# A change to a kernel

A Trainium2 kernel in Tile for eight cores. Each change is traced through the code before it is run; then its result is given, and at the end why.

## The inputs

From the reference program:

~~~python
kernel_name = 'mk_xattn_seq_d1_seqx_r8_237627'
_drawn_inputs = setup_float32
def setup_float32(seed: int=0):
    np.random.seed(seed)
    _w = jnp.asarray
    def _rec_inputs():
        import jax
        import jax.numpy as jnp
        _rk = jax.random.key(0)
        x = -0.0002928 + 1 * jax.random.normal(jax.random.fold_in(_rk, 1), (64, 64, 256), jnp.float32)
        _lenS = 64 - jax.random.randint(jax.random.fold_in(_rk, 7), (64,), 0, max(1, 64 // 4) + 1, jnp.int32)
        _lenS2 = 64 - jax.random.randint(jax.random.fold_in(_rk, 8), (64,), 0, max(1, 64 // 4) + 1, jnp.int32)
        _ctx_2048P = jax.random.normal(jax.random.fold_in(_rk, 11), (64, 16, 256), jnp.float32)
        _ctx_2048c = jax.random.dirichlet(jax.random.fold_in(_rk, 511), 0.3 * jnp.ones((16,), jnp.float32), (64, 64))
        _ctx_2048t = jnp.einsum('bsk,bkd->bsd', _ctx_2048c, _ctx_2048P)
        _ctx_2048t = _ctx_2048t * jax.lax.rsqrt(jnp.mean(jnp.square(_ctx_2048t)) + 1e-12) * 0.953939
        ctx_2048 = -1.39393e-06 + 0.999914 * (_ctx_2048t + 0.3 * jax.random.normal(jax.random.fold_in(_rk, 611), (64, 64, 256), jnp.float32))
        return (x, ctx_2048)
    x, ctx_2048 = _rec_inputs()
    def _L0_xattn_setup():
        import jax, jax.numpy as jnp
        import numpy as np
        N, C, S, S2, H, CTX = (4, 64, 256, 256, 8, 64)
        EPS = 1e-05
        key = jax.random.key(0)
        ks = jax.random.split(key, 6)
        sd = lambda fan: 1.0 / np.sqrt(fan)
        return {'input': jax.random.normal(ks[0], (N, C, S), jnp.float32), 'context': jax.random.normal(ks[1], (N, CTX, S2), jnp.float32), 'gamma': jnp.ones((C,), jnp.float32), 'beta': jnp.zeros((C,), jnp.float32), 'Wq': jax.random.normal(ks[2], (C * H, C), jnp.float32) * sd(C), 'bq': jnp.zeros((C * H,), jnp.float32), 'Wkv': jax.random.normal(ks[3], (C * H * 2, CTX), jnp.float32) * sd(CTX), 'bkv': jnp.zeros((C * H * 2,), jnp.float32), 'Wo': jax.random.normal(ks[4], (C, C * H), jnp.float32) * sd(C * H), 'bo': jnp.zeros((C,), jnp.float32)}
    _L0_xattn_all = _L0_xattn_setup()
    _L0_xattn_in = {k: v for k, v in _L0_xattn_all.items() if k in ('gamma', 'beta', 'Wq', 'bq', 'Wkv', 'bkv', 'Wo', 'bo')}
    del _L0_xattn_all
    return {'x': x, 'ctx_2048': ctx_2048, 'L0_xattn_gamma': _L0_xattn_in['gamma'], 'L0_xattn_beta': _L0_xattn_in['beta'], 'L0_xattn_Wq': _L0_xattn_in['Wq'], 'L0_xattn_bq': _L0_xattn_in['bq'], 'L0_xattn_Wkv': _L0_xattn_in['Wkv'], 'L0_xattn_bkv': _L0_xattn_in['bkv'], 'L0_xattn_Wo': _L0_xattn_in['Wo'], 'L0_xattn_bo': _L0_xattn_in['bo']}
def setup_float32(seed=0):
    import zlib
    import numpy as np
    out = dict(_drawn_inputs(seed))
    spreads = {'L0_xattn_gamma': (1.0, 0.2),
     'L0_xattn_beta': (0.0, 0.1),
     'L0_xattn_bq': (0.0, 0.1),
     'L0_xattn_bkv': (0.0, 0.1),
     'L0_xattn_bo': (0.0, 0.1)}
    factors = {}
    for name, (base, spread) in spreads.items():
        noise = np.random.default_rng([zlib.crc32(name.encode()), seed]).standard_normal(out[name].shape)
        drawn = base * np.exp(spread * noise) if base else spread * noise
        out[name] = jnp.asarray(drawn.astype(out[name].dtype))
    for name, factor in factors.items():
        out[name] = (out[name] * factor).astype(out[name].dtype)
    return out
def setup_inputs():
    return {k: jnp.asarray(v).astype(jnp.bfloat16) for k, v in setup_float32(0).items()}
~~~

## The kernel

This version passes the check below.

~~~python
from contextlib import ExitStack
from concourse import bass, mybir
BF16 = mybir.dt.bfloat16
F32 = mybir.dt.float32
ALU = mybir.AluOpType
ACTF = mybir.ActivationFunctionType
ENG = mybir.EngineType
CORES = ("core_a", "core_b", "hbm")
def input_shard_spec():
    return {"x": (CORES, None, None), "ctx_2048": (CORES, None, None)}
def col2(v):
    a = v[:]
    return bass.AP(tensor=a.tensor, offset=a.offset, ap=[[0, 2], [1, 64], [1, 1]])
def kernel(tc, ins, outs):
    nc = tc.nc
    x, ctx = ins["x"], ins["ctx_2048"]
    gamma, beta = ins["L0_xattn_gamma"], ins["L0_xattn_beta"]
    wq, bq = ins["L0_xattn_Wq"], ins["L0_xattn_bq"]
    wkv, bkv = ins["L0_xattn_Wkv"], ins["L0_xattn_bkv"]
    wo, bo = ins["L0_xattn_Wo"], ins["L0_xattn_bo"]
    out = outs[0]
    with ExitStack() as es:
        const = es.enter_context(tc.sbuf_pool(name="const", bufs=1))
        work = es.enter_context(tc.sbuf_pool(name="work", bufs=3))
        ps_s = es.enter_context(tc.psum_pool(name="ps_s", bufs=2))
        ps_z = es.enter_context(tc.psum_pool(name="ps_z", bufs=1))
        ps_b = es.enter_context(tc.psum_pool(name="ps_b", bufs=1))
        es.enter_context(tc.manual_schedule(engines={ENG.PE, ENG.DVE, ENG.Activation, ENG.SP, ENG.Pool}))
        x_sb = const.tile([128, 4, 256], BF16, name="x_sb")
        nc.sync.dma_start(out=x_sb[:, 0, :], in_=x[0:2].rearrange("t c s -> (t c) s"))
        nc.sync.dma_start(out=x_sb[:, 1:4, :], in_=x[2:8].rearrange("(j t) c s -> (t c) j s", t=2))
        wq_sb = const.tile([128, 4, 64], BF16, name="wq_sb")
        nc.sync.dma_start(out=wq_sb[:], in_=wq[:, :].rearrange("(h p) c -> p h c", p=128))
        wk_sb = const.tile([128, 4, 64], BF16, name="wk_sb")
        nc.sync.dma_start(out=wk_sb[:], in_=wkv[0:512, :].rearrange("(h p) c -> p h c", p=128))
        gb_sb = const.tile([128, 2], BF16, name="gb_sb")
        nc.sync.dma_start(out=gb_sb[:, 0:1], in_=col2(gamma))
        ctxd = const.tile([128, 8, 256], BF16, name="ctxd")
        for dup in range(2):
            nc.sync.dma_start(out=ctxd[64 * dup : 64 * dup + 64, 0:2], in_=ctx[0:2].rearrange("b d s -> d b s"))
        for dup in range(2):
            nc.sync.dma_start(out=ctxd[64 * dup : 64 * dup + 64, 2:8], in_=ctx[2:8].rearrange("b d s -> d b s"))
        wv_sb = const.tile([128, 4, 64], BF16, name="wv_sb")
        nc.sync.dma_start(out=wv_sb[:], in_=wkv[512:1024, :].rearrange("(h p) c -> p h c", p=128))
        wo_sb = const.tile([64, 512], BF16, name="wo_sb")
        nc.sync.dma_start(out=wo_sb[:], in_=wo[:, :])
        bq_sb = const.tile([128, 4], BF16, name="bq_sb")
        beta_sb = const.tile([128, 64], BF16, name="beta_sb")
        nc.gpsimd.dma_start(out=beta_sb[:], in_=bass.AP(tensor=beta[:].tensor, offset=beta[:].offset, ap=[[0, 128], [1, 64]]))
        nc.gpsimd.dma_start(out=bq_sb[:], in_=bq[:].rearrange("(h p) -> p h", p=128))
        bv_sb = const.tile([128, 4], BF16, name="bv_sb")
        nc.sync.dma_start(out=bv_sb[:], in_=bkv[512:1024].rearrange("(h p) -> p h", p=128))
        nc.sync.dma_start(out=gb_sb[:, 1:2], in_=col2(bo))
        one = const.tile([128, 1], F32, name="one")
        nc.vector.memset(one[:, 0:1], 1.0)
        half = const.tile([128, 3], F32, name="half")
        nc.gpsimd.memset(half[:], -0.5)
        junk = const.tile([128, 256], BF16, name="junk")
        nc.scalar.activation(out=junk[:, 0:1], in_=one[:, 0:1], func=ACTF.Exp)
        warm = const.tile([128, 512], BF16, name="warm")
        nc.vector.memset(warm[:], 1.0)
        blk = const.tile([128, 3, 128], F32, name="blk")
        nc.vector.memset(blk[:], 0.0)
        nc.vector.memset(blk[0:64, 0, :], 1.0 / 16384)
        nc.vector.memset(blk[64:128, 1, :], 1.0 / 16384)
        nc.vector.memset(blk[0:64, 2, 0:64], 1.0 / 16384)
        nc.vector.memset(blk[64:128, 2, 64:128], 1.0 / 16384)
        a_sb = [const.tile([128, 2, 2, 128], BF16, name=f"a_sb{hq}") for hq in range(2)]
        nc.gpsimd.memset(a_sb[0][:], 0.0)
        nc.gpsimd.memset(a_sb[1][:], 0.0)
        ident = const.tile([128, 128], BF16, name="ident")
        nc.gpsimd.memset(ident[:], 1.0)
        nc.gpsimd.affine_select(
            out=ident[:], in_=ident[:], pattern=[[-1, 128]], compare_op=ALU.is_equal,
            fill=0.0, base=0, channel_multiplier=1,
        )
        ctxT = const.tile([128, 8, 2, 65], BF16, name="ctxT")
        nc.gpsimd.memset(ctxT[:, :, :, 64:65], 1.0)
        w_ps = ps_s.tile([128, 2, 512], F32, name="s_ps")
        small = w_ps[:, 1, 0:32]
        a_ps = ps_z.tile([128, 2, 512], F32, name="z_ps")
        pair = ps_b.tile([128, 2, 512], F32, name="pair")
        bank = [pair[:, i, :] for i in range(2)]
        def spin(n, w=512):
            for _ in range(n):
                nc.tensor.matmul(bank[1][:, 0:w], lhsT=warm[:, 0:128], rhs=warm[:, 0:w], start=True, stop=True)
        st = const.tile([128, 4, 2], F32, name="st")
        sm = const.tile([128, 5, 2], F32, name="sm")
        m2 = const.tile([128, 5], F32, name="m2")
        nv = const.tile([128, 5], F32, name="nv")
        rs = const.tile([128, 5], F32, name="rs")
        nm = const.tile([128, 5], F32, name="nm")
        gbf = const.tile([128, 2], F32, name="gbf")
        qb_t = const.tile([128, 4, 64], F32, name="qb_t")
        qb_f = const.tile([128, 4], F32, name="qb_f")
        qb_b = const.tile([128, 4], BF16, name="qb_b")
        gs = [[const.tile([128, 2, 2, 256], BF16, name=f"g{j}_{hq}") for hq in range(2)] for j in range(4)]
        nb = const.tile([128, 2, 4], F32, name="nb")
        us = const.tile([128, 8], F32, name="us")
        xn = const.tile([128, 4, 256], BF16, name="xn")
        junk2 = const.tile([128, 256], BF16, name="junk2")
        def square(j):
            nc.scalar.activation(out=junk[:], in_=x_sb[:, j, :], func=ACTF.Square, accum_out=st[:, j, 1:2])
        def total(j):
            nc.vector.tensor_scalar(
                out=junk2[:], in0=x_sb[:, j, :], scalar1=1.0, scalar2=0.0, op0=ALU.mult, op1=ALU.add, accum_out=st[:, j, 0:1],
            )
        def fold(hp):
            for par in range(2):
                r = slice(64 * par, 64 * par + 64)
                for t in range(2):
                    nc.tensor.matmul(
                        a_ps[64 * t : 64 * t + 64, par, 64 * hp : 64 * hp + 64],
                        lhsT=wq_sb[r, hp, :], rhs=wk_sb[r, hp, :], start=True, stop=True,
                    )
        def fold_out(hq, t, eng):
            r = slice(64 * t, 64 * t + 64)
            dst = a_sb[hq][r, t].rearrange("p h (a d) -> p a h d", a=2)
            src = a_ps[r, :, 128 * hq : 128 * hq + 128].rearrange("p a (h d) -> p a h d", h=2)
            if eng is nc.scalar:
                nc.scalar.activation(out=dst, in_=src, func=ACTF.Identity, scale=gbf[r, 0:1])
            else:
                nc.vector.tensor_scalar(out=dst, in0=src, scalar1=gbf[r, 0:1], scalar2=None, op0=ALU.mult)
        def colsum(hq):
            for hi in range(2):
                c = 16 + 2 * hq + hi
                nc.tensor.matmul(small[:, c : c + 1], lhsT=a_sb[hq][:, 0, hi, :], rhs=warm[:, 0:1], start=True, stop=True)
        def first(t, hq, bk):
            for hi in range(2):
                nc.tensor.matmul(bank[bk][:, 256 * hi : 256 * hi + 256], lhsT=a_sb[hq][:, t, hi, :], rhs=x_sb[:, 0, :], start=True, stop=True)
        def first_out(t, hq, bk):
            nc.vector.scalar_tensor_tensor(
                out=gs[0][hq][:, t], in0=bank[bk].rearrange("p (h q) -> p h q", h=2), scalar=rs[:, t : t + 1],
                in1=nb[:, t, 2 * hq : 2 * hq + 2].unsqueeze(2).to_broadcast([128, 2, 256]), op0=ALU.mult, op1=ALU.add,
            )
        def moments(c):
            nc.vector.tensor_copy(out=sm[:, c, :], in_=small[:, 2 * c.start : 2 * c.stop].rearrange("p (i k) -> p i k", k=2))
            yield
            nc.vector.tensor_tensor(out=m2[:, c], in0=sm[:, c, 0], in1=sm[:, c, 0], op=ALU.mult)
            yield
            nc.vector.tensor_tensor(out=nv[:, c], in0=sm[:, c, 1], in1=m2[:, c], op=ALU.subtract)
            yield
            nc.vector.tensor_scalar(out=nv[:, c], in0=nv[:, c], scalar1=0.0, scalar2=1e-5, op0=ALU.max, op1=ALU.add)
            nc.gpsimd.tensor_tensor(out=rs[:, c], in0=nv[:, c], in1=half[:, 0 : c.stop - c.start], op=ALU.pow)
            yield
        def moments(c):
            nc.vector.tensor_copy(out=sm[:, c, :], in_=small[:, 2 * c.start : 2 * c.stop].rearrange("p (i k) -> p i k", k=2))
            yield
            nc.vector.tensor_tensor(out=m2[:, c], in0=sm[:, c, 0], in1=sm[:, c, 0], op=ALU.mult)
            yield
            nc.vector.tensor_tensor(out=nv[:, c], in0=sm[:, c, 1], in1=m2[:, c], op=ALU.subtract)
            yield
            nc.vector.tensor_scalar(out=nv[:, c], in0=nv[:, c], scalar1=0.0, scalar2=1e-5, op0=ALU.max, op1=ALU.add)
            nc.gpsimd.tensor_tensor(out=rs[:, c], in0=nv[:, c], in1=half[:, 0 : c.stop - c.start], op=ALU.pow)
            yield
        def context(b0, b1, c_ps):
            n = 2 * (b1 - b0)
            c_ps = c_ps[:, 0 : 64 * n].rearrange("p (i d) -> p i d", d=64)
            for i in range(n):
                b, kt = b0 + i // 2, i % 2
                nc.tensor.transpose(c_ps[:, i, :], ctxd[64:128, b, 128 * kt : 128 * kt + 128], ident[64:128, 64:128])
            nc.vector.tensor_copy(out=ctxT[:, b0:b1, :, 0:64], in_=c_ps.rearrange("p (b k) d -> p b k d", k=2))
        spin(5)
        for j in range(4):
            square(j)
        total(0)
        nc.gpsimd.tensor_tensor(out=qb_t[:], in0=wq_sb[:], in1=beta_sb[:].unsqueeze(1).to_broadcast([128, 4, 64]), op=ALU.mult)
        total(1)
        for t in range(2):
            nc.tensor.matmul(small[:, 2 * t : 2 * t + 2], lhsT=blk[:, t, :], rhs=st[:, 0, :], start=True, stop=True)
        spin(1)
        for hp in range(4):
            fold(hp)
        total(2)
        m = moments(slice(0, 2))
        next(m)
        total(3)
        next(m)
        nc.vector.tensor_reduce(out=qb_f[:], in_=qb_t[:], op=ALU.add, axis=mybir.AxisListType.X)
        next(m)
        nc.vector.tensor_tensor(out=qb_b[:], in0=qb_f[:], in1=bq_sb[:], op=ALU.add)
        nc.vector.tensor_copy(out=gbf[:, 0:1], in_=gb_sb[:, 0:1])
        next(m)
        fold_out(0, 0, nc.scalar)
        fold_out(1, 0, nc.scalar)
        fold_out(0, 1, nc.scalar)
        fold_out(1, 1, nc.scalar)
        nc.tensor.matmul(small[:, 4:10], lhsT=blk[:, 2, :], rhs=st[:, 1:4, :].rearrange("p a b -> p (a b)"), start=True, stop=True)
        for hp in range(4):
            for par in range(2):
                r = slice(64 * par, 64 * par + 64)
                nc.tensor.matmul(small[r, 12 + hp : 13 + hp], lhsT=wk_sb[r, hp, :], rhs=qb_b[r, hp : hp + 1], start=True, stop=True)
        colsum(0)
        first(0, 0, 0)
        m = moments(slice(2, 5))
        next(m)
        nc.vector.tensor_copy(out=us[:, 0:6], in_=small[:, 12:18])
        next(m)
        nc.vector.scalar_tensor_tensor(out=nm[:, 0:2], in0=sm[:, 0:2, 0], scalar=-1.0, in1=rs[:, 0:2], op0=ALU.mult, op1=ALU.mult)
        next(m)
        for t in range(2):
            nc.vector.scalar_tensor_tensor(
                out=nb[:, t, 0:2], in0=us[:, 4:6], scalar=nm[:, t : t + 1], in1=us[:, 0:2], op0=ALU.mult, op1=ALU.add,
            )
        next(m)
        first_out(0, 0, 0)
        colsum(1)
        first(0, 1, 1)
        c_ps = ps_z.tile([128, 2, 512], F32, name="z_ps")
        context(0, 2, c_ps[:, 0, :].bitcast(BF16))
        nc.vector.tensor_copy(out=us[:, 6:8], in_=small[:, 18:20])
        for t in range(2):
            nc.vector.scalar_tensor_tensor(
                out=nb[:, t, 2:4], in0=us[:, 6:8], scalar=nm[:, t : t + 1], in1=us[:, 2:4], op0=ALU.mult, op1=ALU.add,
            )
        first_out(0, 1, 1)
        nc.gpsimd.tensor_tensor(out=nm[:, 2:5], in0=sm[:, 2:5, 0], in1=rs[:, 2:5], op=ALU.mult)
        for j in range(1, 4):
            nc.gpsimd.tensor_scalar(
                out=xn[:, j, :], in0=x_sb[:, j, :], scalar1=rs[:, j + 1 : j + 2], scalar2=nm[:, j + 1 : j + 2],
                op0=ALU.mult, op1=ALU.subtract,
            )
        woT = const.tile([128, 4, 64], BF16, name="woT")
        bt_sb = const.tile([128, 4, 64], BF16, name="bt_sb")
        ob = const.tile([128, 1], F32, name="ob")
        turned = pair[:, 1, 256:512].bitcast(BF16)
        def out_weights():
            w = turned[:, 0:256].rearrange("p (h c) -> p h c", c=64)
            for hp in range(4):
                nc.tensor.transpose(w[:, hp, :], wo_sb[:, 128 * hp : 128 * hp + 128], ident[0:64, 0:64])
            nc.vector.tensor_copy(out=woT[:], in_=w)
        def out_fold():
            f = pair[:, 0, 256:512].rearrange("p (h c) -> p h c", c=64)
            for hp in range(4):
                for par in range(2):
                    r = slice(64 * par, 64 * par + 64)
                    nc.tensor.matmul(f[r, hp, :], lhsT=wv_sb[r, hp, :], rhs=woT[r, hp, :], start=True, stop=True)
            nc.vector.tensor_copy(out=bt_sb[:], in_=f)
            o = pair[:, 0, 256:257]
            for hp in range(4):
                for t in range(2):
                    nc.tensor.matmul(o[64 * t : 64 * t + 64, :], lhsT=woT[:, hp, :], rhs=bv_sb[:, hp : hp + 1], start=hp == 0, stop=hp == 3)
            nc.vector.tensor_copy(out=gbf[:, 1:2], in_=gb_sb[:, 1:2])
            nc.vector.tensor_tensor(out=ob[:], in0=o, in1=gbf[:, 1:2], op=ALU.add)
        res = [const.tile([128, 256], BF16, name=f"res{j}") for j in range(4)]
        every = [const.tile([128, 8, 256], BF16, name=f"every{j}") for j in range(4)]
        zt = [const.tile([128, 4, 256], BF16, name=f"zt{b}") for b in range(8)]
        p_t, z_t, zn_t = {}, {}, {}
        def scores(n):
            u, kt = n // 2, n % 2
            b, hq = u // 2, u % 2
            s_ps = ps_s.tile([128, 2, 512], F32, name="s_ps")
            for par in range(2):
                r = slice(64 * par, 64 * par + 64)
                nc.tensor.matmul(
                    s_ps[:, par, :], lhsT=ctxd[r, b, 128 * kt : 128 * kt + 128],
                    rhs=gs[b // 2][hq][r, b % 2].rearrange("p h q -> p (h q)"), start=True, stop=True,
                )
            p = p_t[n] = work.tile([128, 2, 2, 256], BF16, name="p", bufs=5)
            nc.scalar.activation(
                out=p[:].rearrange("p a h q -> p (a h q)"), in_=s_ps[:].rearrange("p a c -> p (a c)"), func=ACTF.Exp, scale=0.125,
            )
        z_ps, rc_t = {}, {}
        def values(u):
            b = u // 2
            z = z_ps[u] = ps_z.tile([128, 2, 512], F32, name="z_ps")
            for qt in range(2):
                for hi in range(2):
                    for par in range(2):
                        for kt in range(2):
                            c = 65 * (2 * hi + par)
                            nc.tensor.matmul(
                                z[:, qt, c : c + 65], lhsT=p_t[2 * u + kt][:, par, hi, 128 * qt : 128 * qt + 128],
                                rhs=ctxT[:, b, kt, :], start=kt == 0, stop=kt == 1,
                            )
            rc = rc_t[u] = work.tile([128, 2, 4], F32, name="rc")
            nc.vector.reciprocal(out=rc[:], in_=z[:, :, 0:260].rearrange("p t (h d) -> p t h d", d=65)[:, :, :, 64])
        def scale(u):
            zv = z_ps[u][:, :, 0:260].rearrange("p t (h d) -> p t h d", d=65)
            zn = zn_t[u] = work.tile([128, 2, 4, 64], BF16, name="zn")
            nc.vector.tensor_tensor(out=zn[:], in0=zv[:, :, :, 0:64], in1=rc_t[u][:].unsqueeze(3).to_broadcast([128, 2, 4, 64]), op=ALU.mult)
        def turn(u):
            b, hq = u // 2, u % 2
            t_ps = turned.rearrange("p (h q) -> p h q", h=2)
            for qt in range(2):
                for hi in range(2):
                    nc.tensor.transpose(
                        t_ps[:, hi, 128 * qt : 128 * qt + 128],
                        zn_t[u][:, qt, 2 * hi : 2 * hi + 2, :].rearrange("p a d -> p (a d)"), ident[:],
                    )
            nc.vector.tensor_copy(out=zt[b][:, 2 * hq : 2 * hq + 2, :], in_=t_ps)
        def project(j, hp):
            for t in range(2):
                r = slice(64 * t, 64 * t + 64)
                nc.tensor.matmul(bank[t][:, 0:256], lhsT=a_sb[hp // 2][r, t, hp % 2, :], rhs=xn[r, j, :], start=True, stop=True)
        def project_out(j, hp):
            nc.vector.tensor_scalar(out=gs[j][hp // 2][:, :, hp % 2, :], in0=pair[:, :, 0:256], scalar1=us[:, hp : hp + 1], scalar2=None, op0=ALU.add)
        o_v = out[:, :, :].rearrange("(r j t) c s -> j t c r s", r=8, t=2)
        def finish(j, ts=(0, 1)):
            f_ps = pair[:, 0, 256:512]
            for hp in range(4):
                for t in ts:
                    nc.tensor.matmul(f_ps[64 * t : 64 * t + 64, :], lhsT=bt_sb[:, hp, :], rhs=zt[2 * j + t][:, hp, :], start=hp == 0, stop=hp == 3)
            r = slice(64 * ts[0], 64 * ts[-1] + 64)
            nc.vector.scalar_tensor_tensor(out=res[j][r], in0=f_ps[r], scalar=ob[r], in1=x_sb[r, j, :], op0=ALU.add, op1=ALU.add)
        def send(j):
            inc = cc.remote_dma_broadcast_einops(every[j][:], res[j][:], remote_sem=cc.sems[j], repeat="R p f -> S p R f")
            cc.wait_inc(cc.sems[j], inc, acquire=[every[j][:]])
            nc.sync.dma_start(out=o_v[j, 0], in_=every[j][0:64])
            nc.sync.dma_start(out=o_v[j, 1], in_=every[j][64:128])
        with tc.collective(replica_groups=[list(range(8))], shared_outs=[e[:] for e in every], sems=4) as cc:
            scores(0)
            scores(1)
            first(1, 0, 0)
            first_out(1, 0, 0)
            first(1, 1, 1)
            first_out(1, 1, 1)
            scores(2)
            project(1, 0)
            project_out(1, 0)
            for u in range(16):
                if 2 * u + 3 < 32:
                    scores(2 * u + 3)
                values(u)
                scale(u)
                if u >= 1:
                    turn(u - 1)
                if u < 11:
                    project((u + 1) // 4 + 1, (u + 1) % 4)
                    project_out((u + 1) // 4 + 1, (u + 1) % 4)
                if u == 11:
                    out_weights()
                if u == 12:
                    out_fold()
                if u in (12, 13, 14):
                    finish(u - 12)
                    send(u - 12)
                if 2 * u + 4 < 32:
                    scores(2 * u + 4)
                if u == 1:
                    context(2, 4, turned)
                if u == 2:
                    context(4, 8, turned)
            turn(15)
            finish(3)
            send(3)
~~~

## The check

Each version is built for the chip and then run in the instruction-level simulator with its race detector on. The run must end, and the outputs must be finite and agree with the reference within bounds. A version can fail by a data race, a semaphore race, a deadlock, NaN or inf, wrong values, a read of memory that it has not written, or a refusal by the build. The simulator fills memory that was never written with NaN and refuses most reads of bytes that still belong to an earlier tile. Tile gives a tile its slot at its first write; tiles of one tag take their slots in the order in which the code first writes them, while other ready work may be reordered; a deadlock over slots is found when the kernel is built. The race detector takes semaphore waits and drains, with what follows from them, as order. Queue order serves between TensorE's matmuls and transposes, except in the row-tile case below; on another engine it does not order a compute instruction's write after an earlier compute instruction's read, whatever the distance. It also counts as data races, when nothing orders them, two engines on one PSUM bank and 32-partition quadrant, reads included; two matmuls from different row tiles of one tiling mode into one bank and quadrant; and two Pool instructions in which different Q7 cores both read or both write the same 16 partitions, the cores being counted from each operand's start partition. A wait on an engine's compute instruction covers its earlier compute instructions. Most reads of SBUF or PSUM bytes last written under another tensor's name are refused, padding included.

## Change 1, to the kernel above

~~~diff
--- before.py
+++ after.py
@@ -24,17 +24,16 @@
         work = es.enter_context(tc.sbuf_pool(name="work", bufs=3))
         ps_s = es.enter_context(tc.psum_pool(name="ps_s", bufs=2))
         ps_z = es.enter_context(tc.psum_pool(name="ps_z", bufs=1))
-        ps_b = es.enter_context(tc.psum_pool(name="ps_b", bufs=1))
         es.enter_context(tc.manual_schedule(engines={ENG.PE, ENG.DVE, ENG.Activation, ENG.SP, ENG.Pool}))
         x_sb = const.tile([128, 4, 256], BF16, name="x_sb")
         nc.sync.dma_start(out=x_sb[:, 0, :], in_=x[0:2].rearrange("t c s -> (t c) s"))
-        nc.sync.dma_start(out=x_sb[:, 1:4, :], in_=x[2:8].rearrange("(j t) c s -> (t c) j s", t=2))
         wq_sb = const.tile([128, 4, 64], BF16, name="wq_sb")
         nc.sync.dma_start(out=wq_sb[:], in_=wq[:, :].rearrange("(h p) c -> p h c", p=128))
         wk_sb = const.tile([128, 4, 64], BF16, name="wk_sb")
         nc.sync.dma_start(out=wk_sb[:], in_=wkv[0:512, :].rearrange("(h p) c -> p h c", p=128))
         gb_sb = const.tile([128, 2], BF16, name="gb_sb")
         nc.sync.dma_start(out=gb_sb[:, 0:1], in_=col2(gamma))
+        nc.sync.dma_start(out=x_sb[:, 1:4, :], in_=x[2:8].rearrange("(j t) c s -> (t c) j s", t=2))
         ctxd = const.tile([128, 8, 256], BF16, name="ctxd")
         for dup in range(2):
             nc.sync.dma_start(out=ctxd[64 * dup : 64 * dup + 64, 0:2], in_=ctx[0:2].rearrange("b d s -> d b s"))
@@ -78,9 +77,10 @@
         nc.gpsimd.memset(ctxT[:, :, :, 64:65], 1.0)
         w_ps = ps_s.tile([128, 2, 512], F32, name="s_ps")
         small = w_ps[:, 1, 0:32]
-        a_ps = ps_z.tile([128, 2, 512], F32, name="z_ps")
-        pair = ps_b.tile([128, 2, 512], F32, name="pair")
-        bank = [pair[:, i, :] for i in range(2)]
+        early = ExitStack()
+        ps_e = early.enter_context(tc.psum_pool(name="ps_e", bufs=1))
+        bank = [ps_e.tile([128, 512], F32, name=f"bank{i}") for i in range(2)]
+        a_ps = [ps_z.tile([128, 2, 512], F32, name="z_ps"), ps_s.tile([128, 2, 512], F32, name="s_ps")]
         def spin(n, w=512):
             for _ in range(n):
                 nc.tensor.matmul(bank[1][:, 0:w], lhsT=warm[:, 0:128], rhs=warm[:, 0:w], start=True, stop=True)
@@ -110,27 +110,27 @@
                 r = slice(64 * par, 64 * par + 64)
                 for t in range(2):
                     nc.tensor.matmul(
-                        a_ps[64 * t : 64 * t + 64, par, 64 * hp : 64 * hp + 64],
+                        a_ps[hp // 2][64 * t : 64 * t + 64, par, 64 * (hp % 2) : 64 * (hp % 2) + 64],
                         lhsT=wq_sb[r, hp, :], rhs=wk_sb[r, hp, :], start=True, stop=True,
                     )
         def fold_out(hq, t, eng):
             r = slice(64 * t, 64 * t + 64)
             dst = a_sb[hq][r, t].rearrange("p h (a d) -> p a h d", a=2)
-            src = a_ps[r, :, 128 * hq : 128 * hq + 128].rearrange("p a (h d) -> p a h d", h=2)
+            src = a_ps[hq][r, :, 0:128].rearrange("p a (h d) -> p a h d", h=2)
             if eng is nc.scalar:
-                nc.scalar.activation(out=dst, in_=src, func=ACTF.Identity, scale=gbf[r, 0:1])
+                nc.scalar.activation(out=dst, in_=src, func=ACTF.Identity, scale=gb_sb[r, 0:1])
             else:
-                nc.vector.tensor_scalar(out=dst, in0=src, scalar1=gbf[r, 0:1], scalar2=None, op0=ALU.mult)
+                nc.vector.tensor_scalar(out=dst, in0=src, scalar1=gb_sb[r, 0:1], scalar2=None, op0=ALU.mult)
         def colsum(hq):
             for hi in range(2):
                 c = 16 + 2 * hq + hi
                 nc.tensor.matmul(small[:, c : c + 1], lhsT=a_sb[hq][:, 0, hi, :], rhs=warm[:, 0:1], start=True, stop=True)
-        def first(t, hq, bk):
+        def first(t, hq, dst):
             for hi in range(2):
-                nc.tensor.matmul(bank[bk][:, 256 * hi : 256 * hi + 256], lhsT=a_sb[hq][:, t, hi, :], rhs=x_sb[:, 0, :], start=True, stop=True)
-        def first_out(t, hq, bk):
+                nc.tensor.matmul(dst[:, 256 * hi : 256 * hi + 256], lhsT=a_sb[hq][:, t, hi, :], rhs=x_sb[:, 0, :], start=True, stop=True)
+        def first_out(t, hq, src):
             nc.vector.scalar_tensor_tensor(
-                out=gs[0][hq][:, t], in0=bank[bk].rearrange("p (h q) -> p h q", h=2), scalar=rs[:, t : t + 1],
+                out=gs[0][hq][:, t], in0=src.rearrange("p (h q) -> p h q", h=2), scalar=rs[:, t : t + 1],
                 in1=nb[:, t, 2 * hq : 2 * hq + 2].unsqueeze(2).to_broadcast([128, 2, 256]), op0=ALU.mult, op1=ALU.add,
             )
         def moments(c):
@@ -161,59 +161,57 @@
                 nc.tensor.transpose(c_ps[:, i, :], ctxd[64:128, b, 128 * kt : 128 * kt + 128], ident[64:128, 64:128])
             nc.vector.tensor_copy(out=ctxT[:, b0:b1, :, 0:64], in_=c_ps.rearrange("p (b k) d -> p b k d", k=2))
         spin(5)
-        for j in range(4):
-            square(j)
+        square(0)
         total(0)
         nc.gpsimd.tensor_tensor(out=qb_t[:], in0=wq_sb[:], in1=beta_sb[:].unsqueeze(1).to_broadcast([128, 4, 64]), op=ALU.mult)
-        total(1)
         for t in range(2):
             nc.tensor.matmul(small[:, 2 * t : 2 * t + 2], lhsT=blk[:, t, :], rhs=st[:, 0, :], start=True, stop=True)
-        spin(1)
+        m = moments(slice(0, 2))
+        next(m)
         for hp in range(4):
             fold(hp)
+        next(m)
+        nc.vector.tensor_reduce(out=qb_f[:], in_=qb_t[:], op=ALU.add, axis=mybir.AxisListType.X)
+        next(m)
+        total(1)
+        next(m)
+        nc.vector.tensor_tensor(out=qb_b[:], in0=qb_f[:], in1=bq_sb[:], op=ALU.add)
         total(2)
-        m = moments(slice(0, 2))
-        next(m)
         total(3)
-        next(m)
-        nc.vector.tensor_reduce(out=qb_f[:], in_=qb_t[:], op=ALU.add, axis=mybir.AxisListType.X)
-        next(m)
-        nc.vector.tensor_tensor(out=qb_b[:], in0=qb_f[:], in1=bq_sb[:], op=ALU.add)
-        nc.vector.tensor_copy(out=gbf[:, 0:1], in_=gb_sb[:, 0:1])
-        next(m)
         fold_out(0, 0, nc.scalar)
+        square(1)
         fold_out(1, 0, nc.scalar)
+        square(2)
+        square(3)
         fold_out(0, 1, nc.scalar)
         fold_out(1, 1, nc.scalar)
-        nc.tensor.matmul(small[:, 4:10], lhsT=blk[:, 2, :], rhs=st[:, 1:4, :].rearrange("p a b -> p (a b)"), start=True, stop=True)
         for hp in range(4):
             for par in range(2):
                 r = slice(64 * par, 64 * par + 64)
                 nc.tensor.matmul(small[r, 12 + hp : 13 + hp], lhsT=wk_sb[r, hp, :], rhs=qb_b[r, hp : hp + 1], start=True, stop=True)
         colsum(0)
-        first(0, 0, 0)
-        m = moments(slice(2, 5))
-        next(m)
+        first(0, 0, bank[0])
+        nc.vector.scalar_tensor_tensor(out=nm[:, 0:2], in0=sm[:, 0:2, 0], scalar=-1.0, in1=rs[:, 0:2], op0=ALU.mult, op1=ALU.mult)
         nc.vector.tensor_copy(out=us[:, 0:6], in_=small[:, 12:18])
-        next(m)
-        nc.vector.scalar_tensor_tensor(out=nm[:, 0:2], in0=sm[:, 0:2, 0], scalar=-1.0, in1=rs[:, 0:2], op0=ALU.mult, op1=ALU.mult)
-        next(m)
         for t in range(2):
             nc.vector.scalar_tensor_tensor(
                 out=nb[:, t, 0:2], in0=us[:, 4:6], scalar=nm[:, t : t + 1], in1=us[:, 0:2], op0=ALU.mult, op1=ALU.add,
             )
-        next(m)
-        first_out(0, 0, 0)
+        first_out(0, 0, bank[0])
         colsum(1)
-        first(0, 1, 1)
-        c_ps = ps_z.tile([128, 2, 512], F32, name="z_ps")
-        context(0, 2, c_ps[:, 0, :].bitcast(BF16))
+        first(0, 1, bank[1])
+        nc.tensor.matmul(small[:, 4:10], lhsT=blk[:, 2, :], rhs=st[:, 1:4, :].rearrange("p a b -> p (a b)"), start=True, stop=True)
+        m = moments(slice(2, 5))
         nc.vector.tensor_copy(out=us[:, 6:8], in_=small[:, 18:20])
+        next(m)
         for t in range(2):
             nc.vector.scalar_tensor_tensor(
                 out=nb[:, t, 2:4], in0=us[:, 6:8], scalar=nm[:, t : t + 1], in1=us[:, 2:4], op0=ALU.mult, op1=ALU.add,
             )
-        first_out(0, 1, 1)
+        next(m)
+        first_out(0, 1, bank[1])
+        next(m)
+        next(m)
         nc.gpsimd.tensor_tensor(out=nm[:, 2:5], in0=sm[:, 2:5, 0], in1=rs[:, 2:5], op=ALU.mult)
         for j in range(1, 4):
             nc.gpsimd.tensor_scalar(
@@ -223,9 +221,8 @@
         woT = const.tile([128, 4, 64], BF16, name="woT")
         bt_sb = const.tile([128, 4, 64], BF16, name="bt_sb")
         ob = const.tile([128, 1], F32, name="ob")
-        turned = pair[:, 1, 256:512].bitcast(BF16)
         def out_weights():
-            w = turned[:, 0:256].rearrange("p (h c) -> p h c", c=64)
+            w = pair[:, 1, 256:512].bitcast(BF16)[:, 0:256].rearrange("p (h c) -> p h c", c=64)
             for hp in range(4):
                 nc.tensor.transpose(w[:, hp, :], wo_sb[:, 128 * hp : 128 * hp + 128], ident[0:64, 0:64])
             nc.vector.tensor_copy(out=woT[:], in_=w)
@@ -281,7 +278,7 @@
             nc.vector.tensor_tensor(out=zn[:], in0=zv[:, :, :, 0:64], in1=rc_t[u][:].unsqueeze(3).to_broadcast([128, 2, 4, 64]), op=ALU.mult)
         def turn(u):
             b, hq = u // 2, u % 2
-            t_ps = turned.rearrange("p (h q) -> p h q", h=2)
+            t_ps = pair[:, 1, 256:512].bitcast(BF16).rearrange("p (h q) -> p h q", h=2)
             for qt in range(2):
                 for hi in range(2):
                     nc.tensor.transpose(
@@ -311,11 +308,17 @@
         with tc.collective(replica_groups=[list(range(8))], shared_outs=[e[:] for e in every], sems=4) as cc:
             scores(0)
             scores(1)
-            first(1, 0, 0)
-            first_out(1, 0, 0)
-            first(1, 1, 1)
-            first_out(1, 1, 1)
+            g_ps = ps_z.tile([128, 2, 512], F32, name="z_ps")
+            first(1, 0, g_ps[:, 0, :])
+            first(1, 1, g_ps[:, 1, :])
+            context(0, 2, bank[0].bitcast(BF16))
             scores(2)
+            first_out(1, 0, g_ps[:, 0, :])
+            first_out(1, 1, g_ps[:, 1, :])
+            early.close()
+            ps_b = es.enter_context(tc.psum_pool(name="ps_b", bufs=1))
+            pair = ps_b.tile([128, 2, 512], F32, name="pair")
+            turned = pair[:, 1, 256:512].bitcast(BF16)
             project(1, 0)
             project_out(1, 0)
             for u in range(16):
~~~

### Trace

1. The hunks in order.
 - Pools: `ps_b` is no longer opened at the start. The load `x_sb[:, 1:4, :]` moves after the gamma load on the SP queue.
 - PSUM tiles: pool `ps_e` (ExitStack `early`, bufs 1) holds `bank0` and `bank1`, each [128, 512] F32. `a_ps` becomes a list of a `z_ps` tile and a second `s_ps` tile. The early `pair` tile and `bank = [pair[:, i, :] ...]` go.
 - Helpers: `fold` and `fold_out` index `a_ps[hp // 2]` and `a_ps[hq]`. The scale is `gb_sb[r, 0:1]` (BF16) in place of `gbf`. `first` and `first_out` take a destination and a source.
 - Prologue: squares, totals, moments, the `small[:, 4:10]` matmul and the `us` copies change order. The `gbf[:, 0:1]` copy and `spin(1)` go. `context(0, 2, ...)` leaves.
 - `turned` is defined later; `out_weights` and `turn` spell it from `pair`.
 - Collective body: `g_ps` (tag `z_ps`), `context(0, 2, bank[0].bitcast(BF16))`, then `early.close()`, a new `ps_b` pool, `pair`, `turned`.

2. PSUM space. Each [128, 2, 512] F32 tile is 4096 bytes per partition, two banks. `ps_s` has 2 slots, so 4 banks; `ps_z` has 2; `ps_e` has two tags of one bank each, so 2. The total is 8 of 8. After `early.close()`, `ps_b` needs 2 banks, the two that `ps_e` gave up. The sum closes exactly.

3. Slots of tag `s_ps`. First writes: `w_ps` by the `small[:, 2 * t : ...]` matmul, then `a_ps[1]` by `fold(2)`, then `scores(0)` and `scores(1)`. Does `scores(0)` wait on something behind it? It may take the slot of `w_ps`, whose last readers are `moments(slice(2, 5))`'s copy at its first `next(m)` and the `us[:, 6:8]` copy, all written earlier. The other slot is that of `a_ps[1]`, last read by `fold_out(1, 1, nc.scalar)` on ScalarE ahead of the Exp instructions. No cycle. Tag `z_ps`: `a_ps[0]`, then `g_ps`, then `values(0)`; `g_ps` is read by `first_out(1, 0, ...)` and `first_out(1, 1, ...)` before `values(0)`. Closed.

4. Moments by hand. For `slice(0, 2)`: copy `small[:, 0:4]` into `sm[:, 0:2]`, square, subtract, clamp plus the Pool power; four `next(m)` calls are present, so `rs[:, 0:2]` is written before `nm[:, 0:2]` reads it. For `slice(2, 5)`: four `next(m)` calls again, after the `small[:, 4:10]` matmul, which needs `st[:, 1:4, :]`; squares 1 to 3 and totals 1 to 3 are all written above it. `nm[:, 2:5]` and `xn` follow the fourth. `nb[:, t, 0:2]` reads `us[:, 4:6]` and `us[:, 0:2]`, copied from `small[:, 12:18]` after `colsum(0)`. Every producer stands before its reader.

5. `fold`: hp 0 writes `a_ps[0][..., par, 0:64]`, hp 1 columns 64:128, hp 2 `a_ps[1]` columns 0:64, hp 3 columns 64:128. `fold_out(hq)` reads `a_ps[hq][r, :, 0:128]`. The row tiles par 0 and 1 go to different banks through the `par` index. Coverage is complete.

6. `scale=gb_sb[r, 0:1]` is a BF16 pointer operand to ScalarE. The Trainium skill (VectorE: DVE Perf Modes) says the Vector engine reads a [P, 1] operand at its own dtype; for ScalarE it names per-partition pointer operands without a dtype. This leaves some chance of a build refusal that no printed line settles. The bytes are written by the gamma DMA. `gbf[:, 0:1]` now has no writer, but its readers are gone too; `out_fold` uses column 1, written just before.

7. `bank[0].bitcast(BF16)` and `src.rearrange(...)` with `src=bank[0]` are applied to the tile rather than to a slice of it. Elsewhere tiles are sliced first. Whether the tile object carries these methods is not printed. As bytes: `context(0, 2, ...)` writes 4 × 64 BF16 into `bank[0]` after `first_out(0, 0, bank[0])` has read it, and Tile orders that write after the read. Transposes overwrite. `ctxT[:, 0:2]` is filled before `values(0)`.

8. Names after `early.close()`. Every user of `bank` must be checked: `spin` (before), `first` and `first_out` (through arguments, before), `context(0, 2, ...)` (before), and `project`. No hunk touches `project`: the hunk at 281 ends in `turn` and the next begins at 311, with the same line shift of 3, so its body still stands as
 `nc.tensor.matmul(bank[t][:, 0:256], lhsT=a_sb[hp // 2][r, t, hp % 2, :], rhs=xn[r, j, :], ...)`.
 Is `bank` rebound to the new `pair`? The lines after the close are `ps_b = ...`, `pair = ps_b.tile(...)`, `turned = pair[:, 1, 256:512].bitcast(BF16)`, then `project(1, 0)`. None assigns `bank`. So `bank[t]` is still the tile `bank0` or `bank1` of the closed pool.

9. Follow `project(1, 0)` and `project_out(1, 0)`. The two matmuls (t = 0, 1) write columns 0:256 of `bank0` and `bank1`. Then `project_out` runs `in0=pair[:, :, 0:256]`. Who wrote `pair[:, :, 0:256]`? In the kernel before the change, `bank[i]` was `pair[:, i, :]`, so the matmuls supplied those bytes. Now the only writers under the name `pair` are `turn`, `out_weights`, `out_fold`, `finish` and the later `context` calls, all in columns 256:512, and all issued later. Columns 0:256 of `pair` are never written by anything.

10. What happens at that read? `pair` gets its slot at its first write, yet its first access is this read. If it is placed, it takes the two banks `ps_e` left, whose bytes were last written as `bank0` and `bank1`, even if the addresses coincide; this read, of bytes last written under another tensor's name, is refused. Were they fresh, they would be NaN from never being written. The read happens on every schedule, at the first `project_out`, and again at every u from 0 to 10.

11. Could an earlier failure take precedence? The write into a tile whose pool is closed could be rejected at build, or bind a release of `bank0` behind later `project` calls while `pair` wants the same banks, which would be a slot cycle. The printed lines do not decide the builder's treatment of a stale tile. The remaining places (`turned` in `context(2, 4, turned)` and `context(4, 8, turned)`, the late-bound `pair` in `turn`, `out_weights`, `out_fold`, `finish`) resolve to the new tile before first use.

12. Weighing. The certain fault is the split between `project`, which writes the old `bank` tiles, and `project_out`, which reads `pair[:, :, 0:256]`, with no writer under that name. It precedes any output. The possible faults are a refusal over the BF16 scale, a tile method or the closed pool, and a slot cycle. The forecast is a failure by a read of memory not written under its own name.

Verdict before the run: it reads memory that it has not written, or goes out of bounds (chance of passing: 3 in 100).

### Result

The version deadlocked.

~~~text
concourse.bass_interp.DeadlockException: Deadlock detected!
Tile z_ps_360 (needed by I-361, InstMatmult from kernel.py::269) is waiting for a slot of tag 'z_ps' (without tag= or offset=, a tile's tag is its name) of pool 'ps_z' (bufs=1); all of that tag's slots are held by z_ps_326.
If the tiles on a line above must be live at the same time, raise bufs= for their tag or give some of them another tag.
Core 0, ins I-313, BassTilePoolBoundary (release boundary of pool ps_e) from kernel.py::318 deadlocked waiting for instruction I-595, InstMatmult from kernel.py::292 to complete in instruction I-313
Core 0, ins I-313, BassTilePoolBoundary (release boundary of pool ps_e) from kernel.py::318 deadlocked waiting for instruction I-674, InstMatmult from kernel.py::292 to complete in instruction I-313
Core 0, ins I-313, BassTilePoolBoundary (release boundary of pool ps_e) from concourse/kern
~~~

## Trying a fix

Steps 8 and 11 found it: the release boundary of `ps_e` (I-313) waits for I-595 and I-674, matmuls on line 292, `project`'s write through the stale `bank`. The waiting `z_ps_360` likely follows from that. The message is cut after these lines. `bank` must name `pair`'s halves.

~~~diff
--- before.py
+++ after.py
@@ -319,4 +319,5 @@
             ps_b = es.enter_context(tc.psum_pool(name="ps_b", bufs=1))
             pair = ps_b.tile([128, 2, 512], F32, name="pair")
+            bank = [pair[:, i, :] for i in range(2)]
             turned = pair[:, 1, 256:512].bitcast(BF16)
             project(1, 0)
~~~

`project` looks `bank` up when called, so every call now writes `pair[:, t, 0:256]`, which `project_out` reads, and nothing after the close uses `bank0` or `bank1`. PSUM stays at 8 of 8 banks, and the release puts the context copy ahead of the first write to `pair`. The pool closed inside the collective and the BF16 scale could still hide a second fault, but a pass is likelier. Chance of passing: 85 in 100.

The patched version stopped with an error in the simulator.

~~~text
concourse.bass_interp.WorkerFailure: Worker process crashed during simulation: 1 (exit code 1), 2 (exit code 1), 3 (exit code 1), 4 (exit code 1), 5 (exit code 1), 6 (exit code 1), 7 (exit code 1), 8 (exit code 1)
Worker 1 raised AssertionError: InstActivation's scale access pattern must be float32, not bfloat16
(The other workers' errors are in this exception's `raised`, and on stderr.)
~~~

### A second try, on top of the first

The first fault is gone: the deadlock no longer appears, and an operand type that it hid now shows. Worker 1 says that the scale access pattern of an `InstActivation` must be float32, not bfloat16; the workers' other errors are not printed. The only activation with a tensor as scale is in `fold_out`, where the change replaced `gbf[r, 0:1]`, F32, by `gb_sb[r, 0:1]`, a slice of a BF16 tile. All four calls pass `nc.scalar`, so each one reaches it. If `fold_out` stays on ScalarE, a repair has to supply gamma in F32, written before `fold_out(0, 0, nc.scalar)`. `gbf` still exists, but the change also dropped the copy into its column 0, so both lines must return. The VectorE branch may keep its BF16 scalar, which that engine converts on load.

~~~diff
--- before.py
+++ after.py
@@ -119,5 +119,5 @@
             src = a_ps[hq][r, :, 0:128].rearrange("p a (h d) -> p a h d", h=2)
             if eng is nc.scalar:
-                nc.scalar.activation(out=dst, in_=src, func=ACTF.Identity, scale=gb_sb[r, 0:1])
+                nc.scalar.activation(out=dst, in_=src, func=ACTF.Identity, scale=gbf[r, 0:1])
             else:
                 nc.vector.tensor_scalar(out=dst, in0=src, scalar1=gb_sb[r, 0:1], scalar2=None, op0=ALU.mult)
@@ -176,4 +176,5 @@
         total(1)
         next(m)
+        nc.vector.tensor_copy(out=gbf[:, 0:1], in_=gb_sb[:, 0:1])
         nc.vector.tensor_tensor(out=qb_b[:], in0=qb_f[:], in1=bq_sb[:], op=ALU.add)
         total(2)
~~~

The scale is F32 again, and its copy stands ahead of all four `fold_out` calls, so column 0 of `gbf` is written before any read. The copy needs only the gamma load and adds no cycle; PSUM stays at 8 banks. `out_fold` writes column 1 alone. The reordered prologue and the two banks passed from `ps_e` to `pair` have not yet run to the end, so a race there is the remaining risk, though every producer stands before its reader. Chance of passing: 90 in 100.

The patched version passed the check.

The pass confirms the rebinding of `bank` together with the F32 scale; the patched version was not run on a chip. The patch cures both faults. It gives up the change's direct BF16 scale and adds back one VectorE copy. In the second try "both lines must return" is too strong: what is needed, as long as the fold stays on ScalarE, is a written F32 scale, which another F32 tile could supply. No printed place needs the same repair, and the unused VectorE branch went untested.

## Why change 1 failed

A pool's release waits for every access to its tiles, those written after the close included. When the next pool needs the same banks, an access of that kind that stands behind a use of the new pool, by a dependence or in the order that `manual_schedule` fixes as here, waits in turn for the release. Before the change `bank` was a view of `pair`, whose pool stayed open to the end.

The second rule is the simulator's assertion: a tensor scale of a ScalarE activation is float32. The F32 tile `gbf` and its copy had met it.

On a chip. The build stops while the instructions are being ordered, so no program exists and nothing reaches a chip.

The trace in hindsight. Steps 8 and 9 found the line at fault: `bank[t]` in `project` was never rebound to `pair`. Step 9 also followed it to the read in `project_out`, and step 12 ranked that first. Step 11 had the right mechanism, a release of `bank0` held behind later `project` calls, but left it open with "The printed lines do not decide the builder's treatment of a stale tile".

The printed statement of the check decides the rank: a deadlock over slots is found when the kernel is built, and a refused read needs a program to run. Step 10's "The read happens on every schedule" is therefore false, since no schedule was found that ends, and step 12 forecast the wrong way of failing. The unwritten columns that `project_out` would read were a real defect all the same, and the patched version removes it.

Step 3's "No cycle" covered `s_ps` only, and the step did not add the pool boundary as a waiter. Its "Closed" for `z_ps` stopped at `values(0)`.

Step 6 rightly doubted the BF16 scale. The refusal came from the simulator once the deadlock was gone, not from the build.

To carry over. When a pool is closed in mid-kernel so that another can take its banks, list every later use of its tiles, helper functions and alias lists included: a use after the close makes the release wait for an instruction behind it. Rank a cycle found at build above a bad read that needs a run. When a cast is dropped, check for each engine which dtype its scalar operand may have.
